# A change to a kernel

A Trainium2 kernel in raw Bass. Each change is traced through the code before it is run; then its result is given, and at the end why.

## The inputs

From the reference program:

~~~python
kernel_name = 'mk_cond_seq_d2_seqx_r4_4ecc62'
~~~

The reference program's inputs, by name, type and shape:

~~~text
x: float32 [16, 256, 256]
cond_1024: float32 [16, 256]
mask_BxS_bf1: bool [16, 256]
L0_cond_w_proj: float32 [512, 256]
L0_cond_b_proj: float32 [512]
L0_cond_rms_weight: float32 [256]
L1_cond_wq: float32 [256, 256]
L1_cond_bq: float32 [256]
L1_cond_wk: float32 [256, 256]
L1_cond_bk: float32 [256]
L1_cond_wv: float32 [256, 256]
L1_cond_bv: float32 [256]
L1_cond_wo: float32 [256, 256]
L1_cond_bo: float32 [256]
L1_cond_ln1_g: float32 [256]
L1_cond_ln1_b: float32 [256]
L1_cond_ada1_w: float32 [256, 512]
L1_cond_ada1_b: float32 [512]
L1_cond_ln2_g: float32 [256]
L1_cond_ln2_b: float32 [256]
L1_cond_ada2_w: float32 [256, 512]
L1_cond_ada2_b: float32 [512]
L1_cond_ff_w1: float32 [256, 1024]
L1_cond_ff_b1: float32 [1024]
L1_cond_ff_w2: float32 [1024, 256]
L1_cond_ff_b2: float32 [256]
~~~

## The kernel

This version passes the check below. Parts that the changes do not touch are left out, as marked.

~~~python
from contextlib import ExitStack
import numpy as np
import concourse.bass as bass
from concourse import mybir
F32 = mybir.dt.float32
F32R = mybir.dt.float32r
U8 = mybir.dt.uint8
ACT = mybir.ActivationFunctionType
ALU = mybir.AluOpType
AX = mybir.AxisListType
P = 128
NB, SEQ, D = 16, 256, 256
NH, HD = 16, 16
FF = 1024
NT = SEQ // P
KD = D // P
MF = FF // P
PAIRS = NH // 2
QUADS = NH // 4
STK = 64
VW = 32
EPS_RMS, EPS_LN, EPS_Q = 1e-6, 1e-5, 1e-5
ROUND = 1.5 * 2.0 ** 23
MASKED = 1e30
V_G, V_B, V_ADA, V_BV, V_F1, V_SPLIT, V_SEL = 0, 4, 8, 16, 18, 26, 27
V_ONE = V_SEL + NB
V_N = V_ONE + 1
R_QK, R_O, R_F, R_N = 0, 2 * D, 3 * D, 4 * D
SETUP_COND = 10
SETUP_WSUM = SETUP_COND + 1
SETUP_WQ = SETUP_WSUM + 2 * KD + 7
SETUP_EMB = SETUP_WQ + 4
SETUP_AFF = SETUP_EMB + 4
SETUP_ALL = SETUP_AFF + 6
PE_CT, PE_SUM, PE_EMB, PE_ADA, PE_BIAS = 1, 2, 3, 4, 5
def build(nc, x_in, cond, cond_t, mask, wproj_t, rows48, vecs, bias_row, rope, ident_in,
          wqkv_in, wo_in, ada1_in, ada2_in, w1_in, w2_in, out):
    with ExitStack() as ctx:
        def sb(name, shape, dt=F32):
            return ctx.enter_context(nc.sbuf_tensor(name, shape, dt))
        def pb(name, shape):
            return ctx.enter_context(nc.psum_tensor(name, shape, F32))
        def sem(name):
            return ctx.enter_context(nc.semaphore(name))
        X = sb("X", [P, NB * NT, D])
# ... lines 46 to 96 left out
        rbc = sb("rbc", [P, KD, SEQ])
        onf = sb("onf", [P, KD, SEQ])
        onT = sb("onT", [P, 2, KD, SEQ], F32R)
        mixed = nc.dram_tensor("mixed", (2, QUADS, P, SEQ), F32, kind="Internal").ap()
        rsums = nc.dram_tensor("rsums", (2, NH, SEQ), F32, kind="Internal").ap()
        prob_flat = prob[:].rearrange("p u h t n -> p (u h t n)")
        wp, wpq = (prob_flat[:, u * KD * 2 * D:(u + 1) * KD * 2 * D].rearrange("p (k n) -> p k n", k=KD) for u in range(2))
        ada_sb = [prob_flat[:, u * KD * 2 * D:(u + 1) * KD * 2 * D].rearrange("p (k n) -> p k n", k=KD) for u in (2, 3)]
        c16, cq16 = on[0:NB, 0, :], on[0:NB, 1, :]
        bv_cols = onf[:].rearrange("p k n -> p (k n)")[:, 0:KD * P].rearrange("p (k n) -> p k n", k=KD)
        emb, emb_h = xh[0:48].rearrange("p t n -> p (t n)"), onT[0:48, 0].rearrange("p k n -> p (k n)")
        brow = qk[:].rearrange("p t n -> p (t n)")
        brow_h = hT[:, 0].rearrange("p a k n -> p (a k n)")
        rot_flat = rot[:].rearrange("p a b n -> p (a b n)")
        wqkv_raw = rot_flat[:, 0:KD * 3 * D].rearrange("p (k n) -> p k n", k=KD)
        wo_raw = rot_flat[:, KD * 3 * D:KD * 4 * D].rearrange("p (k n) -> p k n", k=KD)
        w2_raw = oT[:].rearrange("p u g n -> p (u g n)").rearrange("p (m n) -> p m n", m=MF)
        w1 = tok[:].rearrange("p t a h s -> p (t a h s)").rearrange("p (a k n) -> p a k n", a=2, k=KD)
        g_f = [src.rearrange("p (u m n) -> p u m n", u=2, m=2)[:, u] for src in (
            qk[:].rearrange("p t n -> p (t n)"), rot_flat[:, 2 * NT * D:4 * NT * D]) for u in range(2)]
        g_h, g_l = qst, kst
        yout = rot_flat[:, 0:2 * NT * D].rearrange("p (u t n) -> p u t n", u=2, t=NT)
        s1 = pb("s1", [P, 2, NT, SEQ])
        s2 = pb("s2", [P, 2, NT, SEQ])
        po = pb("po", [P, 2 * SEQ])
        mb = [pb(f"mb{i}", [P, 512]) for i in range(3)]
        ld = {k: sem("ld_" + k) for k in ("wp", "c16", "ident", "ada", "small", "wqkv", "w2", "w1")}
        x_loaded = [sem("x_loaded0"), sem("x_loaded1")]
        zeroed = sem("zeroed")
        dve_setup = sem("dve_setup")
        act_setup = sem("act_setup")
        pool_setup = sem("pool_setup")
        bias_ready, bo_added, b2_added = sem("bias_ready"), sem("bo_added"), sem("b2_added")
        pe_setup = sem("pe_setup")
        squared, rin_s, rin_ready, scaled, x1_ready = (sem(n) for n in ("squared", "rin_s", "rin_ready", "scaled", "x1_ready"))
        bn_s, mv_ready, rstd_s, rstd_ready, xh_ready = (sem(n) for n in ("bn_s", "mv_ready", "rstd_s", "rstd_ready", "xh_ready"))
        sel_ready, ab_done = sem("sel_ready"), sem("ab_done")
        xt_done, h_f, h_hi, hT_ready = (sem(n) for n in ("xt_done", "h_f", "h_hi", "hT_ready"))
        qk_done, rotated, summed, hi_ready, tok_ready = (sem(n) for n in ("qk_done", "rotated", "summed", "hi_ready", "tok_ready"))
        tq_done = [sem("tq_done0"), sem("tq_done1")]
        stk_ready = [sem("stk_ready0"), sem("stk_ready1")]
        s1_done, maxed, mt_done, mrow_ready = (sem(n) for n in ("s1_done", "maxed", "mt_done", "mrow_ready"))
        max_in = [sem("max_in0"), sem("max_in1")]
        s2_done, exped, pv_done, ot_ready = (sem(n) for n in ("s2_done", "exped", "pv_done", "ot_ready"))
        v_done, v_ready, vmask_ready = sem("v_done"), sem("v_ready"), sem("vmask_ready")
        mix_put = [sem("mix_put0"), sem("mix_put1")]
        mix_in = [sem("mix_in0"), sem("mix_in1")]
        sums_in, rsum_ready, rsum_put, rsum_in = (sem(n) for n in ("sums_in", "rsum_ready", "rsum_put", "rsum_in"))
        on_f, on_hi, ont_ready = (sem(n) for n in ("on_f", "on_hi", "ont_ready"))
        wo_done, x2_ready = sem("wo_done"), sem("x2_ready")
        bn2_s, mv2_ready, rstd2_s, rstd2_ready, xh2_ready = (sem(n) for n in ("bn2_s", "mv2_ready", "rstd2_s", "rstd2_ready", "xh2_ready"))
        xt2_done, h2_f, h2_hi, h2T_ready, f1_done = (sem(n) for n in ("xt2_done", "h2_f", "h2_hi", "h2T_ready", "f1_done"))
        gelued, g_hi, g_ready, f2_done, y_ready = (sem(n) for n in ("gelued", "g_hi", "g_ready", "f2_done", "y_ready"))
        stored = [sem("stored0"), sem("stored1")]
        def ff_bank(m):
            return (s1, s2)[m // 4][:, m // 2 % 2, m % 2, :]
        def wait(eng, s, value):
            if not isinstance(value, int) or value > 0:
                eng.wait_ge(s, value)
        def pipeline(eng, iteration):
            for b in range(-3, 2):
                iteration(b, b % 2, b // 2)
            with eng.Fori(0, (NB - 5) // 2) as i:
                for u in range(2):
                    iteration(i * 2 + (2 + u), u, i + 1)
            for b in range(2 + (NB - 5) // 2 * 2, NB):
                iteration(b, b % 2, b // 2)
        def live(b):
            return not isinstance(b, int) or 0 <= b < NB
        def first(b):
            return isinstance(b, int) and b == -3
        def last(b):
            return isinstance(b, int) and b == NB - 1
        def feed_forward(eng, iteration):
            for n in range(1, 4):
                iteration(n, n % 2, n // 2)
            with eng.Fori(0, (NB - 5) // 2) as i:
                for u in range(2):
                    iteration(i * 2 + (4 + u), u, i + 2)
            for n in range(4 + (NB - 5) // 2 * 2, NB + 1):
                iteration(n, n % 2, n // 2)
        block = ctx.enter_context(nc.Block())
        def by(s, per, n):
            return lambda batch: (s, batch * per + n)
        USES = [(0, 1, by(stk_ready[1], 4, 1)), (1, 1, by(stk_ready[1], 4, 2)),
                (2, 1, by(stk_ready[1], 4, 3)), (0, 1, by(stk_ready[1], 4, 4)),
                (1, 0, by(mrow_ready, 2, 2)), (2, 3, by(x1_ready, 1, 1)),
                (0, 2, by(rotated, 2, 1)), (1, 2, by(rotated, 2, 2)),
                (2, 1, by(mrow_ready, 2, 1)),
                (0, 1, by(v_ready, 1, 1)),
                (1, 2, by(stk_ready[0], 4, 1)), (2, 2, by(stk_ready[0], 4, 2)),
                (0, 2, by(stk_ready[0], 4, 3)), (1, 2, by(stk_ready[0], 4, 4)),
                (2, -1, by(x2_ready, 1, 1)), (1, 3, by(h_f, 1, 1))]
        (U_STK1, U_MT1, U_AB, U_QK, U_MT0, U_V, U_STK0, U_WO, U_XT) = (
            (0, 1, 2, 3), 4, 5, (6, 7), 8, 9, (10, 11, 12, 13), 14, 15)
        x2_bank0 = s1[:, 0].rearrange("p t n -> p (t n)")
        def bank(k):
            return mb[USES[k][0]]
        def bank_free(eng, b, k):
            m = USES[k][0]
            while True:
                b, k = (b, k - 1) if k else (b - 1, len(USES) - 1)
                if isinstance(b, int) and b < -3:
                    return
                if USES[k][0] == m and live(b + USES[k][1]):
                    break
            s, value = USES[k][2](b + USES[k][1])
            wait(eng, s, value)
        @block.sync
        def _(sp):
            sp.dma_start(c16, cond).then_inc(ld["c16"], 16)
            sp.dma_start(wp, wproj_t.rearrange("(k p) n -> p k n", p=P)).then_inc(ld["wp"], 16)
            sp.dma_start(ident[:], ident_in).then_inc(ld["ident"], 16)
            sp.dma_start(condT[:], cond_t.rearrange("(k p) n -> p k n", p=P)).then_inc(ld["ada"], 16)
            for n, a in enumerate((ada1_in, ada2_in)):
                sp.dma_start(ada_sb[n], a.rearrange("(k p) n -> p k n", p=P)).then_inc(ld["ada"], 16)
            sp.dma_start(r16[:], rows48).then_inc(ld["small"], 16)
            sp.dma_start(vec[:], vecs).then_inc(ld["small"], 16)
            sp.dma_start(rope_sb[:], rope).then_inc(ld["small"], 16)
            sp.dma_start(mask_u8[:], mask).then_inc(ld["small"], 16)
            sp.wait_ge(zeroed, 1)
            sp.dma_start(brow[0:1, :], bias_row).then_inc(ld["small"], 16)
            sp.dma_start(brow[32:33, :], bias_row).then_inc(ld["small"], 16)
            def load_x(b, par):
                sp.dma_start(X[:, bass.ds(b * NT, NT), :],
                             x_in[bass.ds(b * SEQ, SEQ), :].rearrange("(t p) n -> p t n", p=P)).then_inc(x_loaded[par], 16)
            load_x(0, 0)
            sp.dma_start(wqkv_raw, wqkv_in.rearrange("(k p) n -> p k n", p=P)).then_inc(ld["wqkv"], 16)
            load_x(1, 1)
            sp.dma_start(wo_raw, wo_in.rearrange("(k p) n -> p k n", p=P)).then_inc(ld["wqkv"], 16)
            sp.dma_start(w2_raw, w2_in.rearrange("(m p) n -> p m n", p=P)).then_inc(ld["w2"], 16)
            for b in (2, 3):
                sp.wait_ge(x_loaded[b % 2], 16)
                load_x(b, b % 2)
            sp.dma_start(w1_raw[:], w1_in.rearrange("(k p) n -> p k n", p=P)).then_inc(ld["w1"], 16)
            def maxima_to_stacks(par, u):
                for j in range(2):
                    sp.dma_start(qst[STK * j:STK * j + 1, par, 4 * u:4 * u + 4, :].bitcast(F32),
                                 mrow[32 * u + 4 * j:32 * u + 4 * j + 4, :].bitcast(F32)).then_inc(max_in[u], 16)
            def put_mixed(n, par, c):
                if live(n):
                    wait(sp, ot_ready, 4 * n + 2 * c + 2)
                    sp.dma_start(mixed[par, 2 * c:2 * c + 2].rearrange("g p n -> p g n"),
                                 oT[:, par, 2 * c:2 * c + 2, :]).then_inc(mix_put[c], 16)
                    for g in (2 * c, 2 * c + 1):
                        sp.dma_start(sums[32 * g:32 * g + 32, :], oT[HD:P:VW, par, g, :]).then_inc(sums_in, 16)
            def get_mixed(n, par, c):
                if live(n):
                    wait(sp, mix_put[c], 16 * (n + 1))
                    wait(sp, on_f, n)
                    rows = mixed[par, 2 * c:2 * c + 2].rearrange("g (j r) n -> (g j) r n", r=VW)
                    sp.dma_start(on[:, c, :], rows[:, 0:HD, :]).then_inc(mix_in[c], 16)
            def put_rsum(n, par):
                if live(n):
                    wait(sp, rsum_ready, n + 1)
                    sp.dma_start(rsums[par].rearrange("h (k n) -> (h k) n", k=8), rsum[:]).then_inc(rsum_put, 16)
            def get_rsum(n, par):
                if live(n):
                    wait(sp, rsum_put, 16 * (n + 1))
                    for c in range(KD):
                        rows = rsums[par, 8 * c:8 * c + 8].rearrange("h (o n) -> h o n", o=1)
                        sp.dma_start(rbc[:, c, :], rows.to_broadcast([8, HD, SEQ])).then_inc(rsum_in, 16)
            def iteration(b, par, hb):
                put_mixed(b - 1, 1 - par, 1)
                if live(b):
                    wait(sp, mrow_ready, 2 * b + 2)
                    maxima_to_stacks(par, 1)
                get_mixed(b - 1, 1 - par, 1)
                if live(b) and live(b + 4):
                    wait(sp, x_loaded[par], (hb + 2) * 16)
                    load_x(b + 4, par)
                put_rsum(b - 1, 1 - par)
                get_rsum(b - 1, 1 - par)
                if live(b + 1):
                    wait(sp, mrow_ready, 2 * b + 3)
                    maxima_to_stacks(1 - par, 0)
                put_mixed(b, par, 0)
                get_mixed(b, par, 0)
            pipeline(sp, iteration)
            put_mixed(NB - 1, 1, 1)
# ... lines 277 to 279 left out
            def store(n, par, hn):
                if live(n - 1):
                    wait(sp, y_ready, n)
                    sp.dma_start(out[bass.ds((n - 1) * SEQ, SEQ), :].rearrange("(t p) n -> p t n", p=P),
                                 yout[:, 1 - par]).then_inc(stored[1 - par], 16)
# ... lines 285 to 288 left out
        def _(pool):
# ... lines 290 to 303 left out
            def on_lower(n):
                if live(n):
                    wait(pool, on_hi, n + 1)
                    g.tensor_tensor(onT[:, 1], onf[:], onT[:, 0].bitcast(F32), ALU.subtract).then_inc(ont_ready, 1)
            def iteration(b, par, hb):
                f, s, l = b + 2, b + 1, b + 3
                def inverse_rms():
                    if live(l):
                        wait(pool, squared, l + 1)
                        g.tensor_tensor(ss2[:], ss[:], eps_rms[:], ALU.add).then_inc(rin_s, 1)
                        wait(pool, rin_s, l + 1)
                        wait(pool, scaled, l)
                        g.tensor_tensor(rin[:], ss2[:], neg_half[:, 0:NT], ALU.pow).then_inc(rin_ready, 1)
# ... lines 317 to 324 left out
                def add_bo():
                    if live(f):
                        if isinstance(f, int) and f == 0:
                            pool.wait_ge(bias_ready, 1)
                        wait(pool, xh_ready, f + 1)
                        x1 = X[:, bass.ds(f * NT, NT), :]
                        g.tensor_tensor(x1, x1, bias_sb[:, 0:1, :].to_broadcast([P, NT, D]), ALU.add).then_inc(bo_added, 1)
# ... lines 332 to 336 left out
                def add(t):
                    if live(f):
                        wait(pool, rotated, 2 * f + t + 1)
                        wait(pool, hi_ready, 2 * (f - 1) + t + 1)
                        g.tensor_tensor(qk[:, t, :], rot[:, t, 0, :], rot[:, t, 1, :], ALU.add).then_inc(summed, 1)
# ... lines 342 to 353 left out
                def lower(t):
                    if live(f):
                        wait(pool, hi_ready, 2 * f + t + 1)
                        slots = tok[:, t].rearrange("p a h (s e) -> p a h s e", e=HD)
                        src = qk[:, t, :].rearrange("p (a h e) -> p a h e", a=2, e=HD)
                        g.tensor_tensor(slots[:, 0, :, 3, :], src[:, 0], slots[:, 0, :, 1, :].bitcast(F32), ALU.subtract)
                        g.tensor_tensor(slots[:, 1, :, 2, :], src[:, 1], slots[:, 1, :, 1, :].bitcast(F32), ALU.subtract)
                        g.tensor_copy(slots[:, 1, :, 0, 1:2],
                                      mask_b[:, bass.ds(f, 1), t:t + 1].to_broadcast([P, NH, 1])).then_inc(tok_ready, 1)
# ... lines 363 to 370 left out
                if early:
                    add_bo()
                if last(b):
                    rstd2(0)
                    pool.wait_ge(act_setup, 4)
                    g.tensor_tensor(w1[:, 1], w1_raw[:], w1[:, 0].bitcast(F32), ALU.subtract).then_inc(pool_setup, 1)
                    h2_lower(0, 0)
                on_lower(b - 1)
                if last(b):
                    rstd2(1)
            pool.wait_ge(ld["small"], 16 * 6)
            def rstd2(n):
                if live(n):
                    wait(pool, mv2_ready, n + 1)
                    g.tensor_tensor(var2[:], mv[:, :, 1], eps_ln[:], ALU.add).then_inc(rstd2_s, 1)
                    wait(pool, rstd2_s, n + 1)
                    wait(pool, xh2_ready, n)
                    g.tensor_tensor(rstd[:], var2[:], neg_half[:], ALU.pow).then_inc(rstd2_ready, 1)
            def h2_lower(n, par):
                if live(n):
                    wait(pool, h2_hi, n + 1)
                    g.tensor_tensor(hT[:, par, 1], hf[:], hT[:, par, 0].bitcast(F32), ALU.subtract).then_inc(h2T_ready, 1)
            def g_lower(n, par, i):
                if live(n):
                    wait(pool, g_hi, 4 * n + i + 1)
                    m = slice(2 * i, 2 * i + 2)
                    g.tensor_tensor(g_l[:, par, m, :], g_f[i], g_h[:, par, m, :].bitcast(F32), ALU.subtract).then_inc(g_ready, 1)
            def add_b2(n):
                if live(n):
                    wait(pool, xh2_ready, n + 1)
                    x2 = X[:, bass.ds(n * NT, NT), :]
                    g.tensor_tensor(x2, x2, bias_sb[:, 1:2, :].to_broadcast([P, NT, D]), ALU.add).then_inc(b2_added, 1)
            def ff_iteration(n, par, hn):
                rstd2(n + 1)
                g_lower(n, par, 0)
                g_lower(n, par, 1)
                h2_lower(n + 1, 1 - par)
                g_lower(n, par, 2)
                add_b2(n - 1)
                g_lower(n, par, 3)
# ... lines 411 to 419 left out
        def _(act):
            def exp(b, p):
                if live(b):
                    wait(act, s2_done, 8 * b + p + 1)
                    if p % 2 == 0:
                        wait(act, pv_done, 4 * b + p // 2 - 1)
                    nc.scalar.activation(prob[:, (p // 2) % 2, 2 * (p % 2):2 * (p % 2) + 2].rearrange("p j t n -> p (j t n)"),
                                         s2[:].rearrange("p j t n -> p (j t n)"), ACT.Exp,
                                         scale=1.0 / float(np.sqrt(HD))).then_inc(exped, 1)
            def mix_out(b, par, g):
                if live(b):
                    wait(act, pv_done, 4 * b + g + 1)
                    if g == 0:
                        for put in mix_put:
                            wait(act, put, 16 * (b - 1))
                        wait(act, sums_in, 16 * QUADS * (b - 1))
                    nc.scalar.copy(oT[:, par, g, :], po[:, 0:SEQ]).then_inc(ot_ready, 1)
            def stack(n, par, u, w):
                if live(n):
                    t, keys = w // 2, w % 2
                    src = bank((U_STK0, U_STK1)[u][w])[:].rearrange("p (i n) -> p i n", i=4)
                    wait(act, tq_done[u], 4 * n + w + 1)
                    wait(act, s2_done, 8 * (n - 2) + 4 * (u + 1))
                    nc.scalar.copy((qst, kst)[keys][:, par, 4 * u:4 * u + 4, t * P:(t + 1) * P], src).then_inc(stk_ready[u], 1)
            def hi(f, t):
                if live(f):
                    wait(act, summed, 2 * f + t + 1)
                    wait(act, tq_done[1], 4 * (f - 1) + 2 * t + 2)
                    slots = tok[:, t].rearrange("p a h (s e) -> p a h s e", e=HD)
                    src = qk[:, t, :].rearrange("p (a h o e) -> p a h o e", a=2, o=1, e=HD)
                    nc.scalar.copy(slots[:, 0, :, 1:3, :], src[:, 0].to_broadcast([P, NH, 2, HD]))
                    nc.scalar.copy(slots[:, 1, :, 1:4:2, :],
                                   src[:, 1].to_broadcast([P, NH, 2, HD])).then_inc(hi_ready, 1)
            def affine2(n, src):
                if live(n):
                    wait(act, xt2_done, n + 1)
                    wait(act, h2T_ready, n)
                    for k in range(KD):
                        a = nc.scalar.activation(hf[:, k, :], src[:, k * SEQ:(k + 1) * SEQ], ACT.Identity,
                                                 bias=aff[:, 1, KD + k, bass.ds(n, 1)], scale=aff[:, 0, KD + k, bass.ds(n, 1)])
                    a.then_inc(h2_f, 1)
            def gelu(n, i):
                if live(n):
                    wait(act, f1_done, 4 * n + i + 1)
                    wait(act, g_ready, 4 * (n - 1) + i + 1)
                    for u in range(2):
                        m = 2 * i + u
                        a = nc.scalar.activation(g_f[i][:, u, :], ff_bank(m), ACT.Gelu, bias=vec[:, V_F1 + m:V_F1 + m + 1])
                    a.then_inc(gelued, 1)
            def ff_iteration(n, par, hn):
                gelu(n, 0)
                gelu(n, 1)
                affine2(n + 1, mb[1])
                gelu(n, 2)
                gelu(n, 3)
            def iteration(b, par, hb):
# ... lines 476 to 499 left out
                exp(b, 2)
                if last(b):
                    affine2(0, x2_bank0)
                exp(b, 3)
# ... lines 504 to 515 left out
                mix_out(b, par, 2)
                if last(b + 1):
                    act.wait_ge(ld["w1"], 16)
                    act.wait_ge(tq_done[1], 4 * NB)
                    nc.scalar.copy(w1[:, 0], w1_raw[:]).then_inc(act_setup, 1)
                if last(b):
                    act.wait_ge(summed, 2 * NB)
                    act.wait_ge(tok_ready, 2 * NB)
                if live(l):
                    wait(act, xt_done, l + 1)
                    wait(act, hT_ready, l)
                    for k in range(KD):
                        a = nc.scalar.activation(hf[:, k, :], bank(U_XT)[:, k * SEQ:(k + 1) * SEQ], ACT.Identity,
                                                 bias=aff[:, 1, k, bass.ds(l, 1)], scale=aff[:, 0, k, bass.ds(l, 1)])
                    a.then_inc(h_f, 1)
            pipeline(act, iteration)
            affine2(1, mb[1])
# ... lines 533 to 539 left out
        def _(dve):
            v = nc.vector
            count = [0]
            def step(ins):
                count[0] += 1
                ins.then_inc(dve_setup, 1)
                dve.wait_ge(dve_setup, count[0])
# ... lines 547 to 575 left out
            dve.wait_ge(ld["small"], 16 * 6)
            dve.wait_ge(pe_setup, PE_EMB)
            step(v.tensor_tensor(emb, mb[2][0:48, :], r16[:, 0:2 * D], ALU.add))
            step(v.scalar_tensor_tensor(out=emb[:, 0:D], in0=emb[:, 0:D], scalar=1.0, in1=r16[:, 2 * D:3 * D],
                                        op0=ALU.add, op1=ALU.mult))
            step(v.tensor_copy(emb_h, emb))
            step(v.scalar_tensor_tensor(out=emb_r[:], in0=emb_h.bitcast(F32), scalar=vec[0:48, V_SPLIT:V_SPLIT + 1], in1=emb,
                                        op0=ALU.mult, op1=ALU.add))
            assert count[0] == SETUP_EMB
            dve.wait_ge(pe_setup, PE_ADA)
            def column(c, n):
                return vec[:, c:c + n].rearrange("p (m o) -> p m o", o=1).to_broadcast([P, n, NB])
            step(v.tensor_tensor(aff_s[:].rearrange("p s m b -> p (s m) b"), po[:, 0:8 * NB].rearrange("p (m b) -> p m b", b=NB),
                                 column(V_ADA, 8), ALU.add))
            step(v.scalar_tensor_tensor(out=aff[:, 0], in0=aff_s[:, 1], scalar=1.0, in1=column(V_G, 4), op0=ALU.add, op1=ALU.mult))
            step(v.scalar_tensor_tensor(out=aff[:, 1], in0=aff_s[:, 1], scalar=1.0, in1=column(V_B, 4), op0=ALU.add, op1=ALU.mult))
            step(v.tensor_tensor(aff[:, 1], aff[:, 1], aff_s[:, 0], ALU.add))
            assert count[0] == SETUP_AFF
            def setup_rest():
                step(v.tensor_copy(brow_h, brow))
                step(v.scalar_tensor_tensor(out=brow_r[:], in0=brow_h.bitcast(F32), scalar=vec[:, V_SPLIT:V_SPLIT + 1], in1=brow,
                                            op0=ALU.mult, op1=ALU.add))
                dve.wait_ge(zeroed, 11)
                step(v.tensor_copy(ones_r[:], vec[:, V_ONE:V_ONE + 1].to_broadcast([P, P])))
                step(v.tensor_copy(mask_f[:], mask_u8[:]))
                step(v.tensor_scalar(mask_b[:], mask_f[:], -1.0, MASKED, ALU.add, ALU.mult))
                step(v.tensor_copy(bv_cols, vec[:, V_BV:V_BV + KD].rearrange("p (k o) -> p k o", o=1).to_broadcast([P, KD, P])))
                assert count[0] == SETUP_ALL
                dve.wait_ge(pool_setup, 3)
            def maxima(s, p):
                if live(s):
                    u, i = p // 4, p % 4
                    wait(dve, s1_done, 8 * s + p + 1)
                    if i == 0:
                        wait(dve, mt_done, 2 * (s - 1) + u + 1)
                    dst = nmax[:, u].rearrange("p t (j i) -> p j t i", i=4)
                    v.tensor_reduce(dst[:, 8 * u:8 * u + 2, :, i:i + 1], s1[:], AX.X, ALU.max, negate=True).then_inc(maxed, 1)
            def maxima_row(n, u):
                if live(n):
                    wait(dve, mt_done, 2 * n + u + 1)
                    wait(dve, max_in[u], 32 * n)
                    v.tensor_copy(mrow[32 * u:32 * u + 8, :], bank((U_MT0, U_MT1)[u])[32 * u:32 * u + 8, 0:SEQ]).then_inc(mrow_ready, 1)
            def rotate(f, t):
                if live(f):
                    src = bank(U_QK[t])[:].rearrange("p (h e) -> p h e", e=HD)
                    swap = bank(U_QK[t])[:].rearrange("p (h i two) -> p h i two", i=HD // 2, two=2)[:, :, :, ::-1]
                    wait(dve, qk_done, 2 * f + t + 1)
                    wait(dve, summed, 2 * (f - 1) + t + 1)
                    v.tensor_tensor(rot[:, t, 0, :].rearrange("p (h e) -> p h e", e=HD), src,
                                    rope_sb[:, 0, t:t + 1, :].to_broadcast([P, 2 * NH, HD]), ALU.mult)
                    v.tensor_tensor(rot[:, t, 1, :].rearrange("p (h i two) -> p h i two", i=HD // 2, two=2), swap,
                                    rope_sb[:, 1, t:t + 1, :].rearrange("p o (i two) -> p o i two", two=2)
                                    .to_broadcast([P, 2 * NH, HD // 2, 2]), ALU.mult).then_inc(rotated, 1)
            def invert(n):
                if live(n):
                    wait(dve, sums_in, 16 * QUADS * (n + 1))
                    wait(dve, rsum_put, 16 * n)
                    v.reciprocal(rsum[:], sums[:]).then_inc(rsum_ready, 1)
            def normalise(n):
                if live(n):
                    for c in range(KD):
                        wait(dve, mix_in[c], 16 * (n + 1))
                    wait(dve, rsum_in, 16 * KD * (n + 1))
                    wait(dve, ont_ready, n)
                    v.tensor_tensor(onf[:], on[:], rbc[:], ALU.mult).then_inc(on_f, 1)
            def on_upper(n):
                if live(n):
                    wait(dve, on_f, n + 1)
                    wait(dve, wo_done, n)
                    v.tensor_copy(onT[:, 0], onf[:]).then_inc(on_hi, 1)
            def residual(n):
                if live(n):
                    wait(dve, wo_done, n + 1)
                    wait(dve, bo_added, n + 1)
                    x2 = X[:, bass.ds(n * NT, NT), :]
                    v.tensor_tensor(x2, bank(U_WO)[:].rearrange("p (t n) -> p t n", t=NT), x2, ALU.add).then_inc(x2_ready, 1)
            def iteration(b, par, hb):
                f, s, l = b + 2, b + 1, b + 3
                if live(f):
                    wait(dve, h_f, f + 1)
                    wait(dve, v_done, f - 1)
                    v.tensor_copy(hT[:, par, 0], hf[:]).then_inc(h_hi, 1)
                maxima(s, 0)
                if last(b):
                    norm2(0)
                residual(b - 2)
                maxima(s, 1)
                maxima_row(b, 1)
                maxima(s, 2)
                ab = bank(U_AB)[:].rearrange("p (ab o n) -> p ab o n", ab=2, o=1)
                if live(l):
                    wait(dve, rin_ready, l + 1)
                    wait(dve, ab_done, l + 1)
                    for t in range(NT):
                        x1 = X[:, bass.ds(l * NT + t, 1), :]
                        a = v.scalar_tensor_tensor(out=x1, in0=x1, scalar=rin[:, t:t + 1], in1=ab[:, 0],
                                                   op0=ALU.mult, op1=ALU.mult)
                    a.then_inc(scaled, 1)
                    wait(dve, scaled, l + 1)
                    x1 = X[:, bass.ds(l * NT, NT), :]
                    v.tensor_tensor(x1, x1, ab[:, 1].to_broadcast([P, NT, D]), ALU.add).then_inc(x1_ready, 1)
                if isinstance(f, int) and f == 0:
                    dve.wait_ge(pe_setup, PE_BIAS)
                    v.tensor_copy(bias_sb[:].rearrange("p a n -> p (a n)"),
                                  s1[:, 0].rearrange("p t n -> p (t n)")).then_inc(bias_ready, 1)
                rotate(f, 0)
                maxima(s, 3)
                invert(b - 1)
                if last(b):
                    h2_upper(0, 0)
                rotate(f, 1)
                maxima(s, 4)
                maxima_row(s, 0)
                if live(s):
                    wait(dve, v_done, s + 1)
                    wait(dve, pv_done, 4 * b)
                    for t in range(NT):
                        a = v.tensor_scalar(val[:, 1 - par, t, :, 0:HD],
                                            bank(U_V)[:, t * D:(t + 1) * D].rearrange("p (h e) -> p h e", e=HD),
                                            mask_f[:, bass.ds(s, 1), t], None, ALU.mult)
                    a.then_inc(v_ready, 1)
                maxima(s, 5)
                if live(l):
                    wait(dve, x1_ready, l + 1)
                    v.tensor_copy(wait_pad[:], ident[:, 0:1])
                    for t in range(NT):
                        a = v.bn_stats(bn[:, t, :], X[:, bass.ds(l * NT + t, 1), :].rearrange("p o n -> p (o n)"))
                    a.then_inc(bn_s, 1)
                    wait(dve, bn_s, l + 1)
                    v.tensor_copy(wait_pad[:], ident[:, 0:1])
                    for t in range(NT):
                        a = v.bn_aggr(mv[:, t, :], bn[:, t, :])
                    a.then_inc(mv_ready, 1)
                normalise(b - 1)
                maxima(s, 6)
                on_upper(b - 1)
                if last(b):
                    norm2(1)
                if live(l):
                    wait(dve, rstd_ready, l + 1)
                    wait(dve, xt_done, l)
                    for t in range(NT):
                        a = v.tensor_scalar(xh[:, t, :], X[:, bass.ds(l * NT + t, 1), :].rearrange("p o n -> p (o n)"),
                                            mv[:, t, 0:1], rstd[:, t:t + 1], ALU.subtract, ALU.mult)
                    a.then_inc(xh_ready, 1)
                if first(b):
                    setup_rest()
                maxima(s, 7)
            def h2_upper(n, par):
                if live(n):
                    wait(dve, h2_f, n + 1)
                    wait(dve, f1_done, 4 * (n - 1))
                    v.tensor_copy(hT[:, par, 0], hf[:]).then_inc(h2_hi, 1)
            def norm2(n):
                if live(n):
                    for t in range(NT):
                        a = v.bn_stats(bn[:, t, :], X[:, bass.ds(n * NT + t, 1), :].rearrange("p o n -> p (o n)"))
                    a.then_inc(bn2_s, 1)
                    wait(dve, bn2_s, n + 1)
                    v.tensor_copy(wait_pad[:], ident[:, 0:1])
                    for t in range(NT):
                        a = v.bn_aggr(mv[:, t, :], bn[:, t, :])
                    a.then_inc(mv2_ready, 1)
                    wait(dve, rstd2_ready, n + 1)
                    wait(dve, xt2_done, n)
                    for t in range(NT):
                        a = v.tensor_scalar(xh[:, t, :], X[:, bass.ds(n * NT + t, 1), :].rearrange("p o n -> p (o n)"),
                                            mv[:, t, 0:1], rstd[:, t:t + 1], ALU.subtract, ALU.mult)
                    a.then_inc(xh2_ready, 1)
            def g_upper(n, par, i):
                if live(n):
                    if i == 0:
                        wait(dve, f2_done, n - 1)
                    wait(dve, gelued, 4 * n + i + 1)
                    v.tensor_copy(g_h[:, par, 2 * i:2 * i + 2, :], g_f[i]).then_inc(g_hi, 1)
            def ff_iteration(n, par, hn):
                norm2(n + 1)
                if isinstance(n, int) and n == 1:
                    residual(NB - 1)
                g_upper(n, par, 0)
                g_upper(n, par, 1)
# ... lines 757 to 766 left out
            h2_upper(1, 1)
            residual(NB - 2)
            invert(NB - 1)
            dve.wait_ge(s2_done, 8 * NB)
# ... lines 771 to 779 left out
        def _(pe):
            def mm(o, lhs, rhs, start=True, stop=True):
                return nc.tensor.matmul(o, lhs, rhs, start=start, stop=stop, skip_group_check=True)
            def mm3(o, lhs, rhs, start=True, stop=True):
                mm(o, lhs[0], rhs[0], start, False)
                mm(o, lhs[0], rhs[1], False, False)
                return mm(o, lhs[1], rhs[0], False, stop)
# ... lines 787 to 808 left out
            def scores(b, par, p):
                if live(b):
                    if p % 4 == 0:
                        wait(pe, max_in[p // 4], 32 * (b + 1))
                    wait(pe, exped, 8 * b + p)
                    for t in range(NT):
                        for j in range(2):
                            r = slice(STK * j, STK * (j + 1))
                            a = mm(s2[:, j, t, :], kst[r, par, p, t * P:(t + 1) * P], qst[r, par, p, :])
                    a.then_inc(s2_done, 1)
            def scores_for_max(s, par, p):
                if live(s):
                    if isinstance(s, int) and s == 0 and p == 0:
                        pe.wait_ge(bias_ready, 1)
                    if p % 4 == 0:
                        wait(pe, stk_ready[p // 4], 4 * (s + 1))
                    wait(pe, maxed, 8 * s + p)
                    for t in range(NT):
                        for j in range(2):
                            r = slice(STK * j, STK * (j + 1))
                            a = mm(s1[:, j, t, :], qst[r, par, p, t * P:(t + 1) * P], kst[r, par, p, :])
                    a.then_inc(s1_done, 1)
            def mix(b, par, g):
                if live(b):
                    wait(pe, exped, 8 * b + 2 * g + 2)
                    if g == 0:
                        wait(pe, v_ready, b + 1)
                        wait(pe, vmask_ready, b + 1)
                    wait(pe, ot_ready, 4 * b + g)
                    for t in range(NT):
                        for j in range(4):
                            a = mm(po[VW * j:VW * (j + 1), 0:SEQ], val[:, par, t, 4 * g + j, :], prob[:, g % 2, j, t, :],
                                   t == 0, t == NT - 1)
                    a.then_inc(pv_done, 1)
            def stack(b, n, u, w):
                if live(n):
                    t, keys, k = w // 2, w % 2, (U_STK0, U_STK1)[u][w]
                    if u == 0 and keys == 0:
                        wait(pe, tok_ready, 2 * n + t + 1)
                    bank_free(pe, b, k)
                    src = tok[:, t, keys].rearrange("p (i j) s -> p i (j s)", j=2).bitcast(F32)
                    for i in range(4):
                        a = nc.tensor.transpose(bank(k)[:, i * P:(i + 1) * P], src[:, 4 * u + i, :], ident[:])
                    a.then_inc(tq_done[u], 1)
            def maxima_t(b, n, u):
                if live(n):
                    k = (U_MT0, U_MT1)[u]
                    wait(pe, maxed, 8 * n + 4 * (u + 1))
                    bank_free(pe, b, k)
                    for t in range(NT):
                        a = nc.tensor.transpose(bank(k)[:, t * P:(t + 1) * P], nmax[:, u, t, :], ident[:])
                    a.then_inc(mt_done, 1)
            def project_qk(b, f, par, t):
                if live(f):
                    if isinstance(f, int) and f == 0 and t == 0:
                        pe.wait_ge(dve_setup, SETUP_ALL)
                        rows = s1[:, 0].rearrange("p t n -> p (t n)")
                        mm(rows, ones_r[:], brow_r[:, R_O:R_N], True, False)
                        for k in range(KD):
                            a = mm(rows[:, 0:D], bv_cols[:, k, :], wo_raw[:, k, :], False, k == KD - 1)
                        a.then_inc(pe_setup, 1)
                        pe.wait_ge(pool_setup, 2)
                    if t == 0:
                        wait(pe, hT_ready, f + 1)
                    bank_free(pe, b, U_QK[t])
                    for k in range(KD):
                        mm3(bank(U_QK[t])[:], [hT[:, par, a, k, t * P:(t + 1) * P] for a in (0, 1)],
                            [wqkv[:, a, k, 0:2 * D] for a in (0, 1)], k == 0, False)
                    mm(bank(U_QK[t])[:], ones_r[:], brow_r[:, R_QK:R_QK + 2 * D], False, True).then_inc(qk_done, 1)
            def project_v(b, s, par):
                if live(s):
                    bank_free(pe, b, U_V)
                    for t in range(NT):
                        for k in range(KD):
                            a = mm3(bank(U_V)[:, t * D:(t + 1) * D], [hT[:, par, a, k, t * P:(t + 1) * P] for a in (0, 1)],
                                    [wqkv[:, a, k, 2 * D:3 * D] for a in (0, 1)], k == 0, k == KD - 1)
                    a.then_inc(v_done, 1)
            def project_out(b, n):
                if live(n):
                    wait(pe, ont_ready, n + 1)
                    bank_free(pe, b, U_WO)
                    for t in range(NT):
                        o = bank(U_WO)[:, t * D:(t + 1) * D]
                        for k in range(KD):
                            a = mm3(o, [onT[:, a, k, t * P:(t + 1) * P] for a in (0, 1)], [wo[:, a, k, :] for a in (0, 1)],
                                    k == 0, k == KD - 1)
                    a.then_inc(wo_done, 1)
            def rows_ab(b, l):
                if live(l):
                    wait(pe, sel_ready, l + 1)
                    bank_free(pe, b, U_AB)
                    mm(bank(U_AB)[:], sel_b[:], emb_r[:]).then_inc(ab_done, 1)
            def x_t(b, l):
                if live(l):
                    wait(pe, xh_ready, l + 1)
                    bank_free(pe, b, U_XT)
                    for k in range(KD):
                        for t in range(NT):
                            a = nc.tensor.transpose(bank(U_XT)[:, k * SEQ + t * P:k * SEQ + (t + 1) * P],
                                                    xh[:, t, k * P:(k + 1) * P], ident[:])
                    a.then_inc(xt_done, 1)
            def iteration(b, par, hb):
                f, s, l, odd = b + 2, b + 1, b + 3, 1 - par
                def attend(p):
                    scores(b, par, p)
                    scores_for_max(s, odd, p)
                    if p == 0:
                        mix(b - 1, odd, 3)
                    elif p % 2 == 0:
                        mix(b, par, p // 2 - 1)
                    if last(b) and p >= 5 and p < 7:
                        pe.wait_ge(pool_setup, 4)
                        ff1(0, 0, p - 5)
                attend(0)
                stack(b, s, 1, 0)
                stack(b, s, 1, 1)
                attend(1)
                stack(b, s, 1, 2)
                stack(b, s, 1, 3)
                maxima_t(b, b, 1)
                if last(b):
                    x2_t(0, x2_bank0)
                attend(2)
                rows_ab(b, l)
                project_qk(b, f, par, 0)
                attend(3)
                project_qk(b, f, par, 1)
                attend(4)
                maxima_t(b, s, 0)
                project_v(b, s, odd)
                attend(5)
                stack(b, f, 0, 0)
                stack(b, f, 0, 1)
                attend(6)
                stack(b, f, 0, 2)
                stack(b, f, 0, 3)
                attend(7)
                project_out(b, b - 1)
                x_t(b, l)
                if last(b):
                    x2_t(1, mb[1])
            def x2_t(n, dst):
                if live(n):
                    wait(pe, xh2_ready, n + 1)
                    wait(pe, h2_f, n)
                    for k in range(KD):
                        for t in range(NT):
                            a = nc.tensor.transpose(dst[:, k * SEQ + t * P:k * SEQ + (t + 1) * P],
                                                    xh[:, t, k * P:(k + 1) * P], ident[:])
                    a.then_inc(xt2_done, 1)
            def ff1(n, par, i):
                if live(n):
                    if i == 0:
                        wait(pe, h2T_ready, n + 1)
                    wait(pe, gelued, 4 * (n - 1) + i + 1)
                    for m in (2 * i, 2 * i + 1):
                        for k in range(KD):
                            a = mm3(ff_bank(m), [w1[:, a, k, m * P:(m + 1) * P] for a in (0, 1)],
                                    [hT[:, par, a, k, :] for a in (0, 1)], k == 0, k == KD - 1)
                    a.then_inc(f1_done, 1)
            def ff2(n, par, t, half):
                if live(n):
                    if t == 0:
                        wait(pe, g_ready, 4 * n + 2 * half + 2)
                        if half == 0:
                            wait(pe, y_ready, n - 1)
                    o = mb[2 * par][:, t * D:(t + 1) * D]
                    for m in range(4 * half, 4 * half + 4):
                        a = mm3(o, [g[:, par, m, t * P:(t + 1) * P] for g in (g_h, g_l)], [w2[:, a, m, :] for a in (0, 1)],
                                m == 0, m == MF - 1)
                    if half and t:
                        a.then_inc(f2_done, 1)
            def ff_iteration(n, par, hn):
                for i in range(4):
                    ff1(n, par, i)
                    if isinstance(n, int) and n == 1:
                        if i == 1:
                            project_out(NB, NB - 1)
                        elif i == 2:
                            pe.wait_ge(x2_ready, NB)
                    ff2(n - 1, 1 - par, i // 2, i % 2)
                    if i == 1:
                        x2_t(n + 1, mb[1])
            pipeline(pe, iteration)
            mix(NB - 1, 1, 3)
            ff1(0, 0, 2)
            ff1(0, 0, 3)
            feed_forward(pe, ff_iteration)
def kernel(**inputs):
    import concourse.bacc as _bacc
    from concourse.bass_utils import run_bass_kernel_spmd as _run
    a = {k: np.ascontiguousarray(v) for k, v in inputs.items()}
    def columns(v):
        return v.reshape(-1, P).T
    inv_freq = (np.float32(1.0) / np.float32(10000.0) ** (np.arange(HD // 2, dtype=np.float32) / np.float32(HD // 2))).astype(np.float32)
    freqs = np.arange(SEQ, dtype=np.float32)[:, None] * inv_freq[None, :]
    cos = np.repeat(np.cos(freqs), 2, axis=1)
    sin = np.repeat(np.sin(freqs), 2, axis=1)
    sin[:, ::2] = -sin[:, ::2]
    rope = np.stack([cos, sin]).astype(np.float32).reshape(2, NT, P, HD).transpose(2, 0, 1, 3)
    split = np.zeros((P, 1), np.float32)
    split[32:] = -1.0
    ones = np.zeros((P, 1), np.float32)
    ones[[0, 32]] = 1.0
    select = np.zeros((P, NB), np.float32)
    select[0:NB] = select[32:32 + NB] = np.eye(NB, dtype=np.float32)
    vecs = np.concatenate([columns(a[k]) for k in (
        "L1_cond_ln1_g", "L1_cond_ln2_g", "L1_cond_ln1_b", "L1_cond_ln2_b")] + [
        columns(a[k])[:, c * KD:(c + 1) * KD] for c in range(2) for k in ("L1_cond_ada1_b", "L1_cond_ada2_b")] + [
        columns(a[k]) for k in ("L1_cond_bv", "L1_cond_ff_b1")] + [split, select, ones], axis=1)
    rows = np.concatenate([a["L0_cond_b_proj"], a["L0_cond_rms_weight"]])
    ins = {
        "x": a["x"].reshape(NB * SEQ, D),
        "cond": a["cond_1024"],
        "cond_t": a["cond_1024"].T,
        "mask": a["mask_BxS_bf1"].view(np.uint8).reshape(NB, NT, P).transpose(2, 0, 1),
        "wproj_t": a["L0_cond_w_proj"].T,
        "rows48": np.broadcast_to(rows, (48, rows.size)),
        "vecs": vecs,
        "bias_row": np.concatenate([a["L1_cond_bq"], a["L1_cond_bk"], a["L1_cond_bo"], a["L1_cond_ff_b2"]])[None, :],
        "rope": rope,
        "ident": np.eye(P, dtype=np.float32),
        "wqkv": np.concatenate([a["L1_cond_wq"], a["L1_cond_wk"], a["L1_cond_wv"]], axis=1),
        "wo": a["L1_cond_wo"],
        "ada1": a["L1_cond_ada1_w"],
        "ada2": a["L1_cond_ada2_w"],
        "w1": a["L1_cond_ff_w1"],
        "w2": a["L1_cond_ff_w2"],
    }
    nc = _bacc.Bacc("TRN2", target_bir_lowering=False, num_devices=1)
    arrays, args = {}, []
    for name, v in ins.items():
        arrays[f"in_{name}"] = v = np.ascontiguousarray(v)
        args.append(nc.dram_tensor(f"in_{name}", v.shape, mybir.dt.from_np(v.dtype), kind="ExternalInput").ap())
    args.append(nc.dram_tensor("out_0", (NB * SEQ, D), F32, kind="ExternalOutput").ap())
    build(nc, *args)
    r = _run(nc, [arrays], core_ids=[0])
    return r.results[0]["out_0"].reshape(NB, SEQ, D)
~~~

## The check

Each version is built for the chip and then run in the instruction-level simulator with its race detector on. The run must end, and the outputs must be finite and agree with the reference within bounds. A version can fail by a data race, a semaphore race, a deadlock, NaN or inf, wrong values, a read of memory that it has not written, or a refusal by the build. The simulator fills memory that was never written with NaN and refuses most reads of bytes that still belong to an earlier tile.

## Change 1, to the kernel above

~~~diff
--- before.py
+++ after.py
@@ -179,16 +179,17 @@
         def by(s, per, n):
             return lambda batch: (s, batch * per + n)
         USES = [(0, 1, by(stk_ready[1], 4, 1)), (1, 1, by(stk_ready[1], 4, 2)),
-                (2, 1, by(stk_ready[1], 4, 3)), (0, 1, by(stk_ready[1], 4, 4)),
-                (1, 0, by(mrow_ready, 2, 2)), (2, 3, by(x1_ready, 1, 1)),
-                (0, 2, by(rotated, 2, 1)), (1, 2, by(rotated, 2, 2)),
-                (2, 1, by(mrow_ready, 2, 1)),
-                (0, 1, by(v_ready, 1, 1)),
-                (1, 2, by(stk_ready[0], 4, 1)), (2, 2, by(stk_ready[0], 4, 2)),
-                (0, 2, by(stk_ready[0], 4, 3)), (1, 2, by(stk_ready[0], 4, 4)),
-                (2, -1, by(x2_ready, 1, 1)), (1, 3, by(h_f, 1, 1))]
-        (U_STK1, U_MT1, U_AB, U_QK, U_MT0, U_V, U_STK0, U_WO, U_XT) = (
-            (0, 1, 2, 3), 4, 5, (6, 7), 8, 9, (10, 11, 12, 13), 14, 15)
+                (2, -2, by(x2_ready, 1, 1)),
+                (0, 1, by(stk_ready[1], 4, 3)), (1, 1, by(stk_ready[1], 4, 4)),
+                (2, 0, by(mrow_ready, 2, 2)), (0, 3, by(x1_ready, 1, 1)),
+                (1, 2, by(rotated, 2, 1)), (2, 2, by(rotated, 2, 2)),
+                (0, 1, by(mrow_ready, 2, 1)),
+                (1, 1, by(v_ready, 1, 1)),
+                (2, 2, by(stk_ready[0], 4, 1)), (0, 2, by(stk_ready[0], 4, 2)),
+                (1, 2, by(stk_ready[0], 4, 3)), (2, 2, by(stk_ready[0], 4, 4)),
+                (1, 3, by(h_f, 1, 1))]
+        (U_STK1, U_WO, U_MT1, U_AB, U_QK, U_MT0, U_V, U_STK0, U_XT) = (
+            (0, 1, 3, 4), 2, 5, 6, (7, 8), 9, 10, (11, 12, 13, 14), 15)
         x2_bank0 = s1[:, 0].rearrange("p t n -> p (t n)")
         def bank(k):
             return mb[USES[k][0]]
@@ -658,9 +659,9 @@
                 maxima(s, 0)
                 if last(b):
                     norm2(0)
-                residual(b - 2)
                 maxima(s, 1)
                 maxima_row(b, 1)
+                residual(b - 2)
                 maxima(s, 2)
                 ab = bank(U_AB)[:].rearrange("p (ab o n) -> p ab o n", ab=2, o=1)
                 if live(l):
@@ -922,6 +923,7 @@
                 attend(0)
                 stack(b, s, 1, 0)
                 stack(b, s, 1, 1)
+                project_out(b, b - 2)
                 attend(1)
                 stack(b, s, 1, 2)
                 stack(b, s, 1, 3)
@@ -943,7 +945,9 @@
                 stack(b, f, 0, 2)
                 stack(b, f, 0, 3)
                 attend(7)
-                project_out(b, b - 1)
+                if last(b):
+                    pe.wait_ge(mrow_ready, 2 * NB)
+                    project_out(b + 1, b - 1)
                 x_t(b, l)
                 if last(b):
                     x2_t(1, mb[1])
@@ -983,6 +987,7 @@
                     ff1(n, par, i)
                     if isinstance(n, int) and n == 1:
                         if i == 1:
+                            pe.wait_ge(x2_ready, NB - 1)
                             project_out(NB, NB - 1)
                         elif i == 2:
                             pe.wait_ge(x2_ready, NB)
~~~

### Trace

1. The hunks, in order.
 - USES and index names: U_WO moves from entry 14 to entry 2 with shift -2 on mb[2]. U_STK1 becomes (0,1,3,4), U_MT1 5 on mb[2], U_AB 6 on mb[0], U_QK 7 and 8 on mb[1] and mb[2], U_MT0 9 on mb[0], U_V 10 on mb[1], U_STK0 11 to 14 on mb[2], mb[0], mb[1], mb[2]. U_XT stays 15 on mb[1].
 - DVE iteration: `residual(b - 2)` moves from before `maxima(s, 1)` to after `maxima_row(b, 1)`.
 - PE iteration: `project_out(b, b - 2)` is added after the first two u=1 stacks.
 - PE iteration end: `project_out(b, b - 1)` goes. On the last trip only, a wait on mrow_ready 32 and `project_out(b + 1, b - 1)` replace it.
 - PE ff_iteration: a wait `x2_ready, NB - 1` is added before `project_out(NB, NB - 1)`.

2. Does the order of USES match the PE issue order? PE in one iteration issues stacks u=1 w=0,1 (entries 0,1), project_out (2), stacks w=2,3 (3,4), maxima_t(b,b,1) (5), rows_ab (6), project_qk t=0 (7) and t=1 (8), maxima_t(b,s,0) (9), project_v (10), stacks u=0 (11,12, then 13,14), x_t (15). The order agrees, so the backward search of `bank_free` finds the true previous occupant.

3. Do the release conditions name the right reader? Entry 2: `by(x2_ready, 1, 1)` at n=b-2 gives b-1, which is what residual(b-2) raises x2_ready to. Entry 5: mrow_ready 2b+2 comes from maxima_row(b,1), since MT0 of batch b supplies 2b+1 in the earlier iteration. Entry 6: x1_ready at l. Entries 7 and 8: rotated 2f+1 and 2f+2. Entry 9: mrow_ready 2s+1. Entry 15: h_f l+1. Each names the last reader of its bank. The consumers all reach their banks through `bank(U_...)`, so the readers follow the table.

4. The early trips. At b=-3, rows_ab (l=0) now writes mb[0], and bank_free returns without a wait because no live earlier use exists. Setup uses of mb[0] in PE lines 787 to 808 are left out; rows_ab still waits for sel_ready, whose Pool lines are left out as well. The printed lines show no conflict. At b=-2, x_t on mb[1] waits for v or QK releases through the table, and QK t=0 on mb[1] waits h_f 1, which `last use k=15 of b=-3` supplies. At b=-3 to 1, project_out(b,b-2) has n = -5 to -1, so `live(n)` is false and nothing is issued.

5. Does onT survive the later project_out? on_upper(n) holds `wait(dve, wo_done, n)`; at DVE iteration b it handles n=b-1 and needs wo_done b-1, given by project_out(b-2) earlier in PE iteration b. PE reads ont_ready b-1 for n=b-2, supplied by Pool's on_lower(b-2) in iteration b-1. onT is ordered both ways.

6. Now the moved residual against the new bank of MT1. PE `maxima_t(b, b, 1)` has k=5, bank mb[2]. bank_free steps back: k=4 is mb[1], k=3 is mb[0], k=2 is mb[2] with shift -2. For a live b-2 the loop breaks there and PE issues wait x2_ready >= (b-2)+1 = b-1. Who raises x2_ready to b-1? Only DVE's `residual(b - 2)`, at n=b-2.

7. Where does DVE reach that residual? The new order is maxima(s,0), maxima(s,1), maxima_row(b,1), residual(b-2). `maxima_row(b, 1)` begins with `wait(dve, mt_done, 2 * n + u + 1)`, which is mt_done >= 2b+2. mt_done is incremented once by each maxima_t: (b,0) was issued in PE iteration b-1 and makes 2b+1; (b,1) in iteration b makes 2b+2. So DVE needs exactly the transpose that PE holds behind x2_ready.

8. Numbers at b=2, the first trip of the Fori (i=0, u=0). project_out(2,0) is issued and makes wo_done 1. PE goes through attend(1) and the stacks of entries 3 and 4. At maxima_t(2,2,1), PE waits maxed >= 24, met in the preceding iteration's maxima, then bank_free waits x2_ready >= 1. x2_ready is 0, since residual ran for n=-5 to -1 only, all dead. DVE completes maxima(3,0) and maxima(3,1), then waits mt_done >= 6 in maxima_row(2,1). mt_done is 5: MT0 and MT1 of batches 0 and 1 give four, and MT0 of batch 2 one.

9. Could some other path free either side? attend(1) needs only maxed 8s+1, which DVE's maxima(3,0) gives. The printed calls of residual are in DVE's iteration, in ff_iteration for NB-1, and after the pipeline for NB-2; none serves n=0 earlier. The symbolic b makes `live` true, and `wait` emits the wait for a non-integer value. Each engine runs its own instruction stream, and the Trainium skill's overview says that engines synchronize only through semaphores, so DVE does not pass its unmet wait to reach residual. The cycle is PE(x2_ready 1) -> DVE residual(0) behind maxima_row(2,1) -> mt_done 6 -> PE. It does not depend on timing.

10. The remaining places. At the last trip, project_out(16,14) searches back from k=2 at b=16: entries 14, 11 and 8 have f=17 and are dead, entry 5 is live at 15, so the wait is mrow_ready 32, equal to the explicit wait. `residual(NB - 2)` after the pipeline serves n=14. In ff_iteration, wait x2_ready 15 is met by that residual, before project_out(16,15) reuses mb[2]. The left-out parts of DVE's ff_iteration do not bear on this. None of these trips is reached anyway.

11. Is anything met before b=2? Iterations -3 to 1 use the same buffers under table-derived waits, with entry 2 dead; operand shapes and engines are unchanged, so nothing in the printed code points to a build refusal. The certain fault on every schedule is the circular wait between PE and DVE at b=2. The forecast is a hang.

Verdict before the run: it deadlocks (chance of passing: 3 in 100).

### Result

The version deadlocked.

~~~text
DeadlockException: Deadlock detected!
simulate(): machine quiescent with 9 timeline(s) still parked — deadlock:
  Core 0: DVE waits for PE, PE waits for DVE.
  The program has branches, so an instruction said to be still to come may never run.
  Core 0: DVE is stuck at I-2342 (RegisterAlu, just before kernel.py:618): mt_done (Sem145) is 5 and must be >= 6. PE I-3860 (Matmult, kernel.py:860) would add 1, but comes 1 instruction after I-3859, where PE is stuck; 10 more instructions would add to it.
  Core 0: PE is stuck at I-3859 (Matmult, kernel.py:860): x2_ready (Sem168) is 0 and must be >= 1. DVE I-2349 (TensorTensor, kernel.py:652) would add 1, but comes 5 instructions after I-2342, where DVE is stuck; 7 more instructions would add to it.
  Core 0: PL is stuck at I-632 (EventSemaphore, just before kernel.py:342): rotated (Sem135) is 8 and must be >= 9. DVE I-2399 (TensorTensor, kernel.py:627) would add 1, but comes 18 instructions after I-2342, where DVE is stuck; 7 more instructions would add to it.
  Core 0: SP is stuck at I-142 (DMACopy, kernel.py:235): mrow_ready (Sem146) is 5 and must be >= 6. DVE I-2344 (TensorCopy, kernel.py:618) would add 1, but comes 1 instruction after I-2342, where DVE is stuck; 10 more instructions would add to it.
  Core 0: ACT is stuck at I-1280 (EventSemaphore, just before kernel.py:427): s2_done (Sem149) is 18 and must be >= 19. PE I-3764 (Matmult, kernel.py:783) adds 1 on each pass of its loop, and PE is 
~~~

## Trying a fix

Steps 7 and 8 found this fault: DVE is parked before line 618 with mt_done 5 of 6, PE at line 860 with x2_ready 0 of 1. The residual must come before `maxima_row(b, 1)`; keeping it after `maxima(s, 1)` preserves the later placement.

~~~diff
--- before.py
+++ after.py
@@ -661,6 +661,6 @@
                     norm2(0)
                 maxima(s, 1)
+                residual(b - 2)
                 maxima_row(b, 1)
-                residual(b - 2)
                 maxima(s, 2)
                 ab = bank(U_AB)[:].rearrange("p (ab o n) -> p ab o n", ab=2, o=1)
~~~

PE issues `project_out(b, b - 2)` before attend(1), so DVE's residual after `maxima(s, 1)` needs nothing behind `maxima_t(b, b, 1)`. It raises x2_ready to b-1, PE transposes, and maxima_row follows. No count or buffer changes. Trips after b=2 have not run yet: the tail at n=14 and n=15, traced through mb[2], looks ordered. Left-out ACT, Pool and setup lines remain the main risk, a modest one. Chance of passing: 91 in 100.

The patched version passed the check.

The run confirms that the order `residual(b - 2)` before `maxima_row(b, 1)` breaks the cycle, and that the tail at n=14 and n=15 ends in the simulator; the patched version was not run on a chip. The patch cures the fault and adds no wait. It gives up only the placement of the residual after `maxima_row(b, 1)`; the new bank table and the later `project_out` stay.

## Why change 1 failed

The rule comes from the code: where an instruction's bank wait needs a consumer on another engine, that consumer must not stand behind a wait that only the held instruction, or a later one of its engine, can satisfy. Before the change, residual came ahead of `maxima_row`, and the bank use before U_MT1 was a stack entry, which ACT releases. A chip would likely hang too (not run): the waits form a cycle without timing.

The trace in hindsight. Steps 6 to 8 decided it, and their values hold. Two statements are false. Step 4 says "x_t on mb[1] waits for v or QK releases" at b=-2; entry 15's previous live use of mb[1] is entry 13, batch 0, so the wait is stk_ready[0] >= 3. Step 9 says that attend(1) "needs only maxed 8s+1"; its `scores` also waits for exped 8b+1, which is 17 at b=2 and was met, since the message gives s2_done as 18. The finding is untouched.

Step 4 also left open the unprinted lines that raise sel_ready and the PE setup uses of mb[0]; the passing run reported no fault there. Step 10's tail trips were not reached in the failing version; the patched version, which keeps those lines, ran through them.

To carry over. When a change reassigns shared PSUM banks or moves a consumer, check for each bank wait that the instruction raising its semaphore does not stand, in its own engine's order, behind a wait that needs the held instruction or a later one of the held engine, directly or through another engine. A wait on an earlier result of that engine is no fault.
